# A change to a kernel

A Trainium2 kernel in raw Bass. Each change is traced through the code before it is run; then its result is given, and at the end why.

## The inputs

From the reference program:

~~~python
kernel_name = 'mk_sandwich_d1_jaxref_r8_7c907a'
~~~

The reference program's inputs, by name, type and shape:

~~~text
L0_attn_x: float32 [16, 512, 128]
L0_attn_w_qkv: float32 [384, 128]
L0_attn_b_qkv: float32 [384]
L0_attn_w_lepe: float32 [128, 1, 3]
L0_attn_b_lepe: float32 [128]
L0_ffn_gate_w: float32 [8, 128]
L0_ffn_gate_b: float32 [8]
L0_ffn_w1: float32 [8, 256, 128]
L0_ffn_b1: float32 [8, 256]
L0_ffn_w3: float32 [8, 256, 128]
L0_ffn_b3: float32 [8, 256]
L0_ffn_w2: float32 [8, 128, 128]
L0_ffn_b2: float32 [8, 128]
L0_ffn_sw1: float32 [256, 128]
L0_ffn_sb1: float32 [256]
L0_ffn_sw3: float32 [256, 128]
L0_ffn_sb3: float32 [256]
L0_ffn_sw2: float32 [128, 128]
L0_ffn_sb2: float32 [128]
~~~

## The kernel

This version passes the check below. Parts that the changes do not touch are left out, as marked.

~~~python
import concourse.bass as bass
from concourse import mybir
from contextlib import ExitStack
F32 = mybir.dt.float32
F32R = mybir.dt.float32r
BF16 = mybir.dt.bfloat16
I32 = mybir.dt.int32
U32 = mybir.dt.uint32
ALU = mybir.AluOpType
ACT = mybir.ActivationFunctionType
AX = mybir.AxisListType
P = 128
B, N, C = 16, 512, 128
H, D = 16, 8
QC = N // P
NE, TOPK, F = 8, 2, 128
EXP_ALL = NE + 1
ALPHA, LIMIT, EPS = 1.702, 7.0, 1e-5
SCALE = 1.0 / (D ** 0.5)
PARTS = 3
ROWS_QK = PARTS * PARTS * D
ROWS_ALL = ROWS_QK + PARTS
QPARTS = 2 * PARTS - 1
HALF = H // 2
# ... lines 25 to 30 stand in the diff
        self.i, self.c = i, c
    def __add__(self, k):
        return Batch(self.i, self.c + k)
    def number(self):
        return self.c if isinstance(self.i, int) else self.i * 2 + self.c
    @property
    def par(self):
        return self.c % 2
    @property
    def live(self):
        return not isinstance(self.i, int) or 0 <= self.c < B
    def done(self, per, extra=0):
        if isinstance(self.i, int):
            return self.c * per + extra
        return self.i * (2 * per) + (self.c * per + extra)
    def done_par(self, per):
        return (self.i + (self.c // 2 + 1)) * per
def due(count):
    return not isinstance(count, int) or count > 0
def attention(nc, x_in, wqkvT, chan, bv, rope_cos, rope_sin, perm, ident, X, load_weights):
    nc.disable_value_cache = True
    es = ExitStack()
    with es:
        def sb(name, shape, dt):
            return es.enter_context(nc.sbuf_tensor(name, shape, dt))
        def sem(name):
            return es.enter_context(nc.semaphore(name))
        WQKV = sb("WQKV", [P, 3 * C], F32)
        PERM = sb("PERM", [P, P], F32)
        IDF = sb("IDF", [P, P], F32)
        IDB = sb("IDB", [P, P], BF16)
        CHAN = sb("CHAN", [P, 7], F32)
        BP1 = sb("BP1", [P, 2], F32)
        BV = sb("BV", [P, C], F32)
        COS = sb("COS", [P, N], F32)
        SIN = sb("SIN", [P, N], F32)
        NHALF = sb("NHALF", [P, QC], F32)
        ST0 = sb("ST0", [P, QC, 6], F32)
        MV0 = sb("MV0", [P, QC, 2], F32)
        VE0 = sb("VE0", [P, QC], F32)
        RS0 = sb("RS0", [P, QC], F32)
        XN = sb("XN", [P, QC, C], F32)
        ST1 = sb("ST1", [P, QC, 6], F32)
# ... lines 74 to 79 stand in the diff
        MX = sb("MX", [P, QC, H], F32)
        MP = sb("MP", [P, 2, QC, PARTS, HALF], BF16)
        MR = sb("MR", [P, 2, QC, HALF], F32)
        XT = sb("XT", [P, 2, N], F32)
        EXQ = sb("EXQ", [P, 2, N], F32)
        EL = sb("EL", [P, 2, N], F32)
        ROT = sb("ROT", [P, 2, N], F32)
# ... lines 87 to 92 stand in the diff
        KS = [sb(f"KS{i}", [P, H, N], BF16) for i in range(2)]
        V = [sb(f"V{i}", [P, QC, H, VW], F32) for i in range(2)]
# ... lines 95 to 102 stand in the diff
        consts = sem("consts_loaded")
        passed = sem("passed")
        zeros_set, ones_set, lead = sem("zeros_set"), sem("ones_set"), sem("constants_set")
        x_loaded = [sem(f"x_loaded{i}") for i in range(2)]
        stats0, aggr0, eps0, rstd0, xn_ready = (sem(s) for s in ("stats0", "aggr0", "eps0", "rstd0", "xn_ready"))
        xT_psum, xT_ready = sem("xT_psum"), sem("xT_ready")
        qk_psum = [sem(f"qk_psum{w}") for w in range(2)]
        qk_exp = [sem(f"qk_exp{w}") for w in range(2)]
        qk_min = [sem(f"qk_min{w}") for w in range(2)]
        qk_elu = [sem(f"qk_elu{w}") for w in range(2)]
        rot_psum = [sem(f"rot_psum{w}") for w in range(2)]
        rot_cos = [sem(f"rot_cos{w}") for w in range(2)]
        rot_sin = [sem(f"rot_sin{w}") for w in range(2)]
        rot_sum = [sem(f"rot_sum{w}") for w in range(2)]
        part1 = [sem(f"part1_{w}") for w in range(2)]
        resid = [sem(f"resid{w}") for w in range(2)]
        part2 = [sem(f"part2_{w}") for w in range(2)]
        part3 = [sem(f"part3_{w}") for w in range(2)]
        parts_stored = [sem(f"parts_stored{w}") for w in range(2)]
        stacked = [[sem(f"stacked{p}{h}") for h in range(2)] for p in range(2)]
        s_psum = sem("s_psum")
        s_max = sem("s_max")
        mx_step = [sem(f"max_split_step{h}") for h in range(2)]
        mT_psum = sem("mT_psum")
        mT_ready = sem("mT_ready")
        m_stored = sem("m_stored")
        m_stacked = [[sem(f"m_stacked{p}{h}") for h in range(2)] for p in range(2)]
        st_psum = sem("st_psum")
        st_exp = sem("st_exp")
        pv_done = sem("pv_done")
        ot_ready = sem("ot_ready")
        oT_psum = sem("oT_psum")
        recip = sem("recip")
# ... lines 136 to 145 stand in the diff
        def misc_bank(use):
            return psM[MISC.index(use) % 2]
        READER = {"xT": (2, xT_ready, 1, 1), "mT1": (0, mT_ready, 2, 2), "q": (2, qk_elu[0], 1, 1),
                  "O3": (-1, o_norm, 4, 4), "k": (2, qk_elu[1], 1, 1), "Rq": (2, rot_sin[0], 1, 1),
                  "Rk": (2, rot_sin[1], 1, 1), "O0": (0, o_norm, 4, 1), "lepeT": (-1, y_ready, 1, 1),
                  "mT0": (1, mT_ready, 2, 1), "O1": (0, o_norm, 4, 2), "V": (1, v_ready, 1, 1),
                  "vT": (1, vT_ready, 1, 1), "O2": (0, o_norm, 4, 3)}
        def misc_freed(pe, t, use):
            n = MISC.index(use)
            for back in range(2, 2 * len(MISC), 2):
                turn, m = divmod(n - back, len(MISC))
                of, reader, per, mine = READER[MISC[m]]
                b = t + turn + of
# ... lines 159 to 164 stand in the diff
                    emit(Batch(0, c))
                with eng.Fori(0, (B - 3 - FIRST) // 2) as i:
                    emit(Batch(i, FIRST))
                    emit(Batch(i, FIRST + 1))
                for c in range(B - 3, B + 1):
                    emit(Batch(0, c))
            return loop
        block = es.enter_context(nc.Block())
        @block.sync
        def _(sp):
            def load_x(b):
                if due(before := (b + (-2)).done_par(16)):
                    sp.wait_ge(x_loaded[b.par], before)
                sp.dma_start(X[:, bass.ds(b.number() * QC, QC), :],
                             x_in[bass.ds(b.number() * QC, QC)].rearrange("q p c -> p q c")).then_inc(x_loaded[b.par], 16)
            def iteration(t):
                if (t + 3).live:
# ... lines 182 to 199 left out
            def stack(t, b, hf):
# ... lines 201 to 205 left out
                for w, S in enumerate((QS, KS)):
                    for r in range(PARTS):
                        first = 0 if w else r
                        sp.dma_start(S[b.par][24 * r:24 * r + 24, HALF * hf:HALF * hf + HALF, :],
                                     SCR[w][b.par, HALF * hf:HALF * hf + HALF, first:first + PARTS].rearrange(
                                         "h a d n -> (a d) h n")).then_inc(stacked[b.par][hf], 16)
            def send_max(b, hf):
                sp.wait_ge(mT_ready, b.done(2, hf + 1))
                sp.dma_start(SCM[b.par, hf], MT[:, hf, :]).then_inc(m_stored, 16)
                sp.wait_ge(m_stored, b.done(32, 16 * (hf + 1)))
                sp.dma_start(QS[b.par][ROWS_QK:ROWS_ALL, HALF * hf:HALF * hf + HALF, :],
                             SCM[b.par, hf].rearrange("(a h) n -> a h n", a=PARTS)).then_inc(m_stacked[b.par][hf], 16)
            everywhere(iteration)(sp)
        @block.tensor
        def _(pe):
            pe.wait_ge(consts, 16 * NCONST)
            pe.wait_ge(lead, 3)
            def scores_t(t, h, kc, k):
                if kc == 0 and h % HALF == 0:
                    hf = h // HALF
                    pe.wait_ge(stacked[t.par][hf], t.done_par(LOADS))
                    pe.wait_ge(m_stacked[t.par][hf], t.done_par(16))
                if due(before := t.done(64, k - 1)):
                    pe.wait_ge(st_exp, before)
                nc.tensor.matmul(psST[k % 2][:], KS[t.par][0:ROWS_ALL, h, kc * P:(kc + 1) * P],
                                 QS[t.par][0:ROWS_ALL, h, :], start=True, stop=True).then_inc(st_psum, 1)
# ... lines 232 to 251 stand in the diff
                pe.wait_ge(ot_ready, b.done(4, g + 1))
                m = misc_bank(use)
                for qc in range(QC):
                    last = nc.tensor.transpose(m[:, qc * P:(qc + 1) * P], OT[:, g % 2, qc * P:(qc + 1) * P], IDF[:])
                last.then_inc(oT_psum, 1)
            def misc(t, s):
                nxt, prep, prev = t + 1, t + 2, t + (-1)
                if s == 0 and prep.live:
                    misc_freed(pe, t, "xT")
                    pe.wait_ge(xn_ready, prep.done(1, 1))
                    m = misc_bank("xT")
                    for qc in range(QC):
                        last = nc.tensor.transpose(m[:, qc * P:(qc + 1) * P], XN[:, qc, :], IDF[:])
                    last.then_inc(xT_psum, 1)
                if s == 1 and t.live:
                    misc_freed(pe, t, "mT1")
                    max_transposes(t, 1, "mT1")
                if s == 2 and prep.live:
                    misc_freed(pe, t, "q")
                    project(prep, 0, "q")
                if s == 3 and prep.live:
                    misc_freed(pe, t, "k")
                    project(prep, 1, "k")
                if s == 4 and prev.live:
                    misc_freed(pe, t, "O3")
                    out_transposes(prev, 3, "O3")
                if s in (5, 6) and prep.live:
                    w = s - 5
                    use = ("Rq", "Rk")[w]
                    misc_freed(pe, t, use)
                    pe.wait_ge(qk_elu[w], prep.done(1, 1))
                    nc.tensor.matmul(misc_bank(use)[:], PERM[:], EL[:, w, :], start=True, stop=True).then_inc(rot_psum[w], 1)
                if s == 7 and t.live:
                    misc_freed(pe, t, "O0")
# ... lines 286 to 292 stand in the diff
                    last.then_inc(lepeT_psum, 1)
                if s == 9 and nxt.live:
                    misc_freed(pe, t, "mT0")
                    max_transposes(nxt, 0, "mT0")
                if s == 10 and t.live:
                    misc_freed(pe, t, "O1")
                    out_transposes(t, 1, "O1")
                if s == 11 and nxt.live:
                    misc_freed(pe, t, "V")
                    pe.wait_ge(xT_ready, nxt.done(1, 1))
                    m = misc_bank("V")
                    for kc in range(QC):
                        last = nc.tensor.matmul(m[:, kc * P:(kc + 1) * P], XT[:, nxt.par, kc * P:(kc + 1) * P],
                                                WQKV[:, 2 * C:3 * C], start=True, stop=True)
                    last.then_inc(v_psum, 1)
                if s == 12 and nxt.live:
                    misc_freed(pe, t, "vT")
# ... lines 310 to 325 left out
            def iteration(t):
                nxt, prev = t + 1, t + (-1)
                for s in range(SLOTS):
                    g, kc = divmod(s, QC)
                    for j in range(HG):
                        if t.live:
                            scores_t(t, HG * g + j, kc, 4 * s + j)
                        if nxt.live:
                            scores(nxt, s, j, 4 * s + j)
                        if j == 1:
                            if s == 0 and prev.live:
                                values(prev, SLOTS - 1)
                            if s > 0 and t.live:
                                values(t, s - 1)
                    misc(t, s)
            everywhere(iteration)(pe)
        @block.scalar
        def _(act):
            for dst, src in ((IDF[:], ident), (WQKV[:], wqkvT), (CHAN[:], chan), (PERM[:], perm),
                             (COS[:], rope_cos), (SIN[:], rope_sin), (BV[:], bv.unsqueeze(0).to_broadcast([P, C]))):
                act.dma_start(dst, src).then_inc(consts, 16)
            load_weights(act)
            act.wait_ge(consts, 16 * NCONST)
# ... lines 349 to 361 stand in the diff
                        act.wait_ge(vT_psum, before)
                    nc.scalar.activation(XT[:, prep.par, :], misc_bank("xT")[:], ACT.Copy).then_inc(xT_ready, 1)
                if s == 2 and t.live:
                    copy_max(t, 1, "mT1")
                if s in (3, 4) and prep.live:
                    w = s - 3
                    act.wait_ge(qk_psum[w], prep.done(1, 1))
                    if due(before := prep.done(1, 0)):
                        act.wait_ge(qk_elu[w], before)
                    nc.scalar.activation(EXQ[:, w, :], misc_bank("qk"[w])[:], ACT.Exp,
                                         bias=CHAN[:, w:w + 1]).then_inc(qk_exp[w], 1)
                if s in (8, 9) and prep.live:
                    w = s - 8
                    act.wait_ge(rot_sum[w], prep.done(1, 1))
                    if due(before := prep.done(16 * (PARTS if w else QPARTS), 0)):
                        act.wait_ge(parts_stored[w], before)
                    nc.scalar.activation(PT[:, w, 0, :], ROT[:, w, :], ACT.Copy).then_inc(part1[w], 1)
                if s in (10, 11) and prep.live:
                    w = s - 10
                    act.wait_ge(resid[w], prep.done(1, 1))
                    nc.scalar.activation(PT[:, w, 1, :], RES[:, w, :], ACT.Copy).then_inc(part2[w], 1)
                if s == 10 and nxt.live:
# ... lines 384 to 391 stand in the diff
                    act.wait_ge(vT_ready, nxt.done(1, 1))
                    if due(before := (nxt + (-2)).done(1, 1)):
                        act.wait_ge(lepeT_psum, before)
                    nc.scalar.activation(LP[:, nxt.par, :], VT[:, 1:N + 1], ACT.Identity,
                                         bias=CHAN[:, 6:7], scale=CHAN[:, 4:5]).then_inc(lepe_mid, 1)
            def copy_max(b, hf, use):
                act.wait_ge(mT_psum, b.done(2, hf + 1))
                if due(before := b.done(32, 16 * (hf + 1) - 32)):
                    act.wait_ge(m_stored, before)
                nc.scalar.activation(MT[:, hf, :], misc_bank(use)[0:PARTS * HALF, 0:N // 2].bitcast(BF16),
                                     ACT.Copy).then_inc(mT_ready, 1)
            def iteration(t):
                for s in range(SLOTS):
                    for j in range(HG):
                        if t.live:
                            k = 4 * s + j
                            act.wait_ge(st_psum, t.done(64, k + 1))
# ... lines 409 to 416 left out
        def _(dve):
            nc.vector.memset(VT[:], 0.0)
            for p in range(2):
                last = nc.vector.memset(V[p][:], 0.0)
            last.then_inc(zeros_set, 1)
            dve.wait_ge(zeros_set, 1)
            for p in range(2):
                last = nc.vector.memset(V[p][:, :, :, D:D + 1], 1.0)
# ... lines 425 to 427 left out
            nc.vector.tensor_scalar(BP1[:], CHAN[:, 0:2], 1.0, None, ALU.add).then_inc(lead, 1)
            dve.wait_ge(lead, 3)
            def elu(b, w):
# ... lines 431 to 437 left out
                nc.vector.scalar_tensor_tensor(out=EL[:, w, :], in0=misc_bank("qk"[w])[:], scalar=BP1[:, w:w + 1],
                                               in1=EXQ[:, w, :], op0=ALU.add, op1=ALU.max).then_inc(qk_elu[w], 1)
            def normalise(b, g, use):
                m = misc_bank(use)[:].rearrange("p (q j v) -> p q j v", q=QC, j=HG)
# ... lines 442 to 446 left out
                if g == 0:
                    if due(before := b.done(1, -1)):
                        dve.wait_ge(z_ready, before)
                y = Y[:, b.par, :, g * HG * D:(g + 1) * HG * D].rearrange("p q (j d) -> p q j d", j=HG)
                nc.vector.tensor_tensor(y, m[:, :, :, 0:D], REC[:].unsqueeze(3).to_broadcast([P, QC, HG, D]),
                                        ALU.mult).then_inc(o_norm, 1)
            def extra(t, s, j):
                nxt, prep, prev, far = t + 1, t + 2, t + (-1), t + 3
# ... lines 455 to 458 left out
                if s in (6, 7) and j == 1 and prep.live:
# ... lines 460 to 463 left out
                    nc.vector.tensor_tensor(RES[:, w, :], misc_bank(("Rq", "Rk")[w])[:], SIN[:],
                                            ALU.mult).then_inc(rot_sin[w], 1)
                if s == 8 and j == 1 and t.live:
                    normalise(t, 0, "O0")
                if s == 9 and j == 1 and prev.live:
                    dve.wait_ge(lepeT_psum, prev.done(1, 1))
                    dve.wait_ge(o_norm, prev.done(4, 4))
                    nc.vector.tensor_tensor(Y[:, prev.par], misc_bank("lepeT")[:].rearrange("p (q c) -> p q c", q=QC),
                                            Y[:, prev.par],
                                            ALU.add).then_inc(y_ready, 1)
                if s == 11 and j == 1 and t.live:
                    normalise(t, 1, "O1")
                if s == 12 and j == 3 and nxt.live:
                    dve.wait_ge(v_psum, nxt.done(1, 1))
                    if due(before := (nxt + (-1)).done(16, 0)):
                        dve.wait_ge(pv_done, before)
                    nc.vector.tensor_tensor(
                        V[nxt.par][:, :, :, 0:D],
# ... lines 482 to 528 stand in the diff
                    for qc in range(QC):
                        last = nc.vector.tensor_scalar(XN[:, qc, :], X[:, far.number() * QC + qc, :], MV0[:, qc, 0:1],
                                                       RS0[:, qc:qc + 1], ALU.subtract, ALU.mult)
                    last.then_inc(xn_ready, 1)
            def iteration(t):
                nxt = t + 1
                for s in range(SLOTS):
                    for j in range(HG):
                        if nxt.live:
                            k = 4 * s + j
                            dve.wait_ge(s_psum, nxt.done(64, k + 1))
# ... lines 540 to 546 stand in the diff
        @block.gpsimd
        def _(pool):
            for p in range(2):
                nc.gpsimd.memset(KS[p][64:96, :, :], 1.0).then_inc(ones_set, 1)
                pool.wait_ge(ones_set, p + 1)
            nc.gpsimd.memset(NHALF[:], -0.5).then_inc(lead, 1)
            pool.wait_ge(consts, 16 * NCONST)
            pool.wait_ge(lead, 3)
            def split_max(b, hf):
                m = MX[:, :, HALF * hf:HALF * hf + HALF]
                n = [MP[:, hf, :, a, :] for a in range(PARTS)]
                r = MR[:, hf]
                pool.wait_ge(s_max, b.done(64, 32 * (hf + 1)))
                if due(before := b.done(2, hf - 1)):
                    pool.wait_ge(mT_psum, before)
                pool.sem_inc(passed, 1)
                step = mx_step[hf]
                nc.gpsimd.tensor_scalar(n[0], m, -1.0, 0.0, ALU.mult, ALU.add).then_inc(step, 1)
                pool.wait_ge(step, b.done(5, 1))
                nc.gpsimd.tensor_tensor(r, m, n[0], ALU.add).then_inc(step, 1)
                pool.wait_ge(step, b.done(5, 2))
                pool.sem_inc(passed, 1)
                nc.gpsimd.tensor_scalar(n[1], r, -1.0, 0.0, ALU.mult, ALU.add).then_inc(step, 1)
                pool.wait_ge(step, b.done(5, 3))
                nc.gpsimd.tensor_tensor(r, r, n[1], ALU.add).then_inc(step, 1)
                pool.wait_ge(step, b.done(5, 4))
                pool.sem_inc(passed, 1)
                nc.gpsimd.tensor_scalar(n[2], r, -1.0, 0.0, ALU.mult, ALU.add).then_inc(step, 1)
            def rsqrt(b, MV, VE, RS, aggr, eps, rstd, free):
                pool.wait_ge(aggr, b.done(1, 1))
                pool.sem_inc(passed, 1)
                nc.gpsimd.tensor_scalar(VE[:], MV[:, :, 1], 1.0, EPS, ALU.mult, ALU.add).then_inc(eps, 1)
                pool.wait_ge(eps, b.done(1, 1))
# ... lines 580 to 589 stand in the diff
                        if due(before := prep.done(1, 0)):
                            pool.wait_ge(resid[w], before)
                        nc.gpsimd.tensor_tensor(ROT[:, w, :], EL[:, w, :], COS[:], ALU.mult).then_inc(rot_cos[w], 1)
                    for w in range(2):
                        pool.wait_ge(rot_cos[w], prep.done(1, 1))
                        pool.wait_ge(rot_sin[w], prep.done(1, 1))
                        nc.gpsimd.tensor_tensor(ROT[:, w, :], ROT[:, w, :], RES[:, w, :], ALU.add).then_inc(rot_sum[w], 1)
                if nxt.live:
                    split_max(nxt, 0)
                for w in range(2):
                    if prep.live:
                        pool.wait_ge(part1[w], prep.done(1, 1))
                        nc.gpsimd.tensor_tensor(RES[:, w, :], ROT[:, w, :], PT[:, w, 0, :], ALU.subtract).then_inc(resid[w], 1)
                    if w == 0 and prev.live:
                        rsqrt(prev, MV1, VE1, RS1, aggr1, eps1, rstd1, z_ready)
                if prep.live:
                    for w in range(2):
# ... lines 607 to 617 stand in the diff
    with es:
        def sb(name, shape, dt):
            return es.enter_context(nc.sbuf_tensor(name, shape, dt))
        def sem(name):
            return es.enter_context(nc.semaphore(name))
        LAG = 3
        HA_BUFS = 3
        WH = [sb(f"WH{m}", [P, EXP_ALL, 2, F], F32R) for m in range(2)]
        WL = [sb(f"WL{m}", [P, EXP_ALL, 2, F], F32R) for m in range(2)]
        GH = sb("GH", [P, NE], F32R)
        GL = sb("GL", [P, NE], F32R)
        GW = sb("GW", [P, NE], F32)
        GB = sb("GB", [P, NE], F32)
        IDF = sb("IDFB", [P, P], F32)
        IOTA = sb("IOTA", [P, NE], F32)
        BIAS = sb("BIAS", [P, 2, 2, EXP_ALL], F32)
        BD = sb("BD", [EXP_ALL, C], F32)
        NHALF = sb("NHALFB", [P, QC], F32)
# ... lines 636 to 666 left out
        Z = sb("ZB", [P, QC, C], F32)
        OUT = sb("OUT", [P, 2, QC, C], F32)
        RING = 6
        psH = [es.enter_context(nc.psum_tensor(f"psH{i}", [P, N], F32)) for i in range(RING)]
        psY = es.enter_context(nc.psum_tensor("psY", [P, N], F32))
        psX = es.enter_context(nc.psum_tensor("psX", [P, N], F32))
        consts, ready = sem("constsB_loaded"), sem("gate_split")
        split = sem("weights_split")
        passed = sem("passedB")
        iota_done, wh_ready = sem("iota_done"), sem("weights_high")
        stats2, aggr2, eps2, rstd2, xn_ready = (sem(s) for s in ("stats2", "aggr2", "eps2", "rstd2", "xn2_ready"))
        stats3, aggr3, eps3, rstd3, z_ready = (sem(s) for s in ("stats3", "aggr3", "eps3", "rstd3", "z3_ready"))
# ... lines 679 to 706 left out
        block = es.enter_context(nc.Block())
# ... lines 708 to 722 left out
        def _(pe):
# ... lines 724 to 754 left out
            def prepare(b, s):
                if s == 2:
                    pe.wait_ge(xn_ready, b.done(1, 1))
# ... lines 758 to 762 left out
                if s == 4:
                    pe.wait_ge(xh_ready, b.done(1, 1))
                    pe.wait_ge(xl_ready, b.done(1, 1))
                    for qc in range(QC):
                        o = psX[:, qc * NE:(qc + 1) * NE]
                        for n, (xx, ww) in enumerate(((XH, GH), (XL, GH), (XH, GL))):
# ... lines 769 to 793 left out
        def _(act):
            act.wait_ge(consts, 16 * NCONST)
            act.wait_ge(weights, 16 * 3)
            nc.scalar.activation(GH[:], GW[:], ACT.Copy).then_inc(wh_ready, 1)
            def prepare(b, s):
                if s == 2:
# ... lines 800 to 802 left out
                    nc.scalar.activation(XH[:, b.par, :], psX[:], ACT.Copy).then_inc(xh_ready, 1)
# ... lines 804 to 806 left out
                if s == EXP_ALL:
# ... lines 808 to 810 left out
                    nc.scalar.activation(CWT[:, b.par, :], psX[0:EXP_ALL, :], ACT.Copy).then_inc(cwT_ready, 1)
# ... lines 812 to 829 left out
            def weigh(b, e):
                act.wait_ge(y_psum, b.done(EXP_ALL, e + 1))
                if e == 0:
                    act.wait_ge(gate_step, b.done(GATE_STEPS, GATE_STEPS))
                    if due(before := b.done(1, -1)):
                        act.wait_ge(z_ready, before)
# ... lines 836 to 838 left out
                for qc in range(QC):
                    to = ACC[:, b.par, qc, :] if e == 0 else YW[:, e % 2, qc, :]
                    last = nc.scalar.activation(to, psY[:, qc * C:(qc + 1) * C], ACT.Copy, scale=CW[:, b.par, qc, e:e + 1])
                last.then_inc(y_read, 1)
            def iteration(t):
                nxt, prev = t + 1, t + (-1)
                for e in range(EXP_ALL):
                    if not t.live and nxt.live:
                        for m, W in enumerate((W1, W3)):
                            last = nc.scalar.activation(WH[m][:, e], W[:, e].rearrange("p (f g) -> p g f", g=2), ACT.Copy)
# ... lines 849 to 870 left out
        def _(dve):
# ... lines 872 to 877 left out
            nc.vector.tensor_tensor(GL[:], GW[:], GH[:].bitcast(F32), ALU.subtract).then_inc(ready, 1)
            def split_weights(e):
                dve.wait_ge(wh_ready, 2 + e)
                for m, W in enumerate((W1, W3)):
                    nc.vector.tensor_tensor(WL[m][:, e], W[:, e].rearrange("p (f g) -> p g f", g=2),
                                            WH[m][:, e].bitcast(F32), ALU.subtract)
                nc.vector.tensor_scalar(W2[:, e], W2[:, e], 0.5, None, ALU.mult).then_inc(split, 1)
            def prepare(b, s):
                def step(n):
                    dve.wait_ge(gate_step, b.done(GATE_STEPS, n))
                if s == (0, 0):
                    for qc in range(QC):
                        last = nc.vector.bn_stats(ST2[:, qc, :], X[:, b.number() * QC + qc, :])
                    last.then_inc(stats2, 1)
                if s == (0, 2):
                    dve.wait_ge(stats2, b.done(1, 1))
                    dve.sem_inc(passed, 1)
# ... lines 895 to 897 left out
                if s == (1, 4):
                    dve.wait_ge(rstd2, b.done(1, 1))
                    for qc in range(QC):
                        last = nc.vector.tensor_scalar(XN[:, qc, :], X[:, b.number() * QC + qc, :], MV2[:, qc, 0:1],
                                                       RS2[:, qc:qc + 1], ALU.subtract, ALU.mult)
                    last.then_inc(xn_ready, 1)
                if s == (3, 1):
                    dve.wait_ge(xh_ready, b.done(1, 1))
                    nc.vector.tensor_tensor(XL[:, b.par, :], psX[:], XH[:, b.par, :].bitcast(F32),
                                            ALU.subtract).then_inc(xl_ready, 1)
                lg = psX[:, 0:QC * NE].rearrange("p (q e) -> p q e", q=QC)
                if s == (4, 3):
                    dve.wait_ge(logits_psum, b.done(1, 1))
                    nc.vector.tensor_reduce(out=GM[:], in_=lg, axis=AX.X, op=ALU.max).then_inc(gate_step, 1)
                if s == (4, 4):
                    step(1)
                    nc.vector.tensor_tensor(GE[:], lg, GM[:].to_broadcast([P, QC, NE]), ALU.subtract).then_inc(gate_step, 1)
                if s == (5, 3):
                    dve.wait_ge(gate_exp, b.done(1, 1))
                    nc.vector.tensor_reduce(out=GS[:], in_=GE[:], axis=AX.X, op=ALU.add).then_inc(gate_step, 1)
# ... lines 918 to 920 left out
                if s == (6, 0):
                    step(4)
                    nc.vector.tensor_tensor(SC[:], GE[:], GR[:].to_broadcast([P, QC, NE]), ALU.mult).then_inc(gate_step, 1)
                if s == (6, 1):
                    step(5)
                    nc.vector.tensor_tensor(BI[:], SC[:], GB[:].unsqueeze(1).to_broadcast([P, QC, NE]),
                                            ALU.add).then_inc(gate_step, 1)
                if s == (6, 2):
                    dve.wait_ge(gate_step, b.done(GATE_STEPS, 6))
                    dve.sem_inc(passed, 1)
# ... lines 931 to 933 left out
                if s == (6, 3):
                    dve.wait_ge(gate_step, b.done(GATE_STEPS, 7))
                    dve.sem_inc(passed, 1)
# ... lines 937 to 948 left out
                if s == (7, 1):
                    step(10)
                    nc.vector.tensor_tensor(PICK[:, 0], PICK[:, 0], PICK[:, 1], ALU.add).then_inc(gate_step, 1)
                if s == (7, 2):
# ... lines 953 to 955 left out
                    nc.vector.tensor_tensor(CW[:, b.par, :, 0:NE], PICK[:, 0], SC[:], ALU.mult).then_inc(gate_step, 1)
            def products(b, e, gl):
# ... lines 958 to 963 left out
                nc.vector.scalar_tensor_tensor(out=T[:, (b.par + e) % 2, :], in0=psH[(4 * e + 2 * gl + 1) % RING][:],
                                               scalar=BIAS[:, 1, gl, e:e + 1], in1=A1[:, (b.par + e) % 2, gl, :],
                                               op0=ALU.add, op1=ALU.mult).then_inc(gl_ready, 1)
# ... lines 967 to 974 left out
            def gated(b, e):
# ... lines 976 to 978 left out
                nc.vector.scalar_tensor_tensor(out=GT[:, (b.par + e) % 2, :], in0=TH[:, (b.par + e) % 2, :], scalar=1.0, in1=G[:, (b.par + e) % 2, :],
                                               op0=ALU.add, op1=ALU.mult).then_inc(gate_done, 1)
            def complete(b):
                dve.wait_ge(y_psum, b.done(EXP_ALL, EXP_ALL))
                dve.wait_ge(summed, b.done(SUMS, SUMS))
                nc.vector.tensor_tensor(ACC[:, b.par], psY[:].rearrange("p (q c) -> p q c", q=QC), ACC[:, b.par],
                                        ALU.add).then_inc(y_read, 1)
            def finish(b, s):
# ... lines 987 to 991 left out
                if s == (3, 0):
                    dve.wait_ge(stats3, b.done(1, 1))
                    dve.sem_inc(passed, 1)
# ... lines 995 to 997 left out
                if s == (4, 2):
# ... lines 999 to 1001 left out
                    for qc in range(QC):
                        last = nc.vector.tensor_scalar(Z[:, qc, :], ACC[:, b.par, qc, :], MV3[:, qc, 0:1],
                                                       RS3[:, qc:qc + 1], ALU.subtract, ALU.mult)
                    last.then_inc(z_ready, 1)
# ... lines 1006 to 1031 left out
        def _(pool):
# ... lines 1033 to 1035 left out
            def rsqrt(b, MV, VE, RS, aggr, eps, rstd, free):
                pool.wait_ge(aggr, b.done(1, 1))
                pool.sem_inc(passed, 1)
                nc.gpsimd.tensor_scalar(VE[:], MV[:, :, 1], 1.0, EPS, ALU.mult, ALU.add).then_inc(eps, 1)
                pool.wait_ge(eps, b.done(1, 1))
                if due(before := b.done(1, 0)):
                    pool.wait_ge(free, before)
                nc.gpsimd.tensor_tensor(RS[:], VE[:], NHALF[:], ALU.pow).then_inc(rstd, 1)
            def add(b, e):
# ... lines 1045 to 1047 left out
                nc.gpsimd.tensor_tensor(ACC[:, b.par], ACC[:, b.par], YW[:, e % 2], ALU.add).then_inc(summed, 1)
            def act_out(b, e):
# ... lines 1050 to 1053 left out
                nc.gpsimd.tensor_tensor(HA[:, e % HA_BUFS, :], GT[:, (b.par + e) % 2, :], L[:, (b.par + e) % 2, :], ALU.mult).then_inc(ha_ready, 1)
            def iteration(t):
                nxt, prev = t + 1, t + (-1)
                for e in range(EXP_ALL):
# ... lines 1058 to 1061 left out
                    if e < LAG - 1 and prev.live:
                        add(prev, EXP_ALL - LAG + e)
                    if e > LAG and t.live:
                        add(t, e - LAG)
                    if e == 0 and nxt.live:
                        rsqrt(nxt, MV2, VE2, RS2, aggr2, eps2, rstd2, xn_ready)
                    if e == 3 and prev.live:
                        rsqrt(prev, MV3, VE3, RS3, aggr3, eps3, rstd3, z_ready)
                    if e == 5 and prev.live:
                        pool.wait_ge(z_ready, prev.done(1, 1))
                        if due(before := (prev + (-2)).done_par(16)):
                            pool.wait_ge(stored[prev.par], before)
                        nc.gpsimd.tensor_tensor(OUT[:, prev.par], X[:, bass.ds(prev.number() * QC, QC), :], Z[:],
                                                ALU.add).then_inc(x2_ready, 1)
            everywhere(iteration)(pool)
def build(nc, x, wqkvT, chan, bv, cos, sin, perm, ident, gate_wT, gate_b, w1T, w3T, w2T, hb, b2, out):
    ctx = ExitStack()
    with ctx:
        def sb(name, shape):
            return ctx.enter_context(nc.sbuf_tensor(name, shape, F32))
        X = sb("X", [P, B * QC, C])
# ... lines 1083 to 1085 left out
        weights = ctx.enter_context(nc.semaphore("weights_loaded"))
# ... lines 1087 to 1089 left out
        attention(nc, x, wqkvT, chan, bv, cos, sin, perm, ident, X, load_weights)
        experts(nc, gate_wT, gate_b, W1, W3, W2, weights, hb, b2, ident, X, out)
# ... lines 1092 to 1136 left out
~~~

## The check

Each version is built for the chip and then run in the instruction-level simulator with its race detector on. The run must end, and the outputs must be finite and agree with the reference within bounds. A version can fail by a data race, a semaphore race, a deadlock, NaN or inf, wrong values, a read of memory that it has not written, or a refusal by the build. The simulator fills memory that was never written with NaN and refuses most reads of bytes that still belong to an earlier tile. The race detector takes semaphore waits and drains, with what follows from them, as order. Queue order serves between TensorE's matmuls and transposes, except in the row-tile case below; on another engine it does not order a compute instruction's write after an earlier compute instruction's read, whatever the distance. It also counts as data races, when nothing orders them, two engines on one PSUM bank and 32-partition quadrant, reads included; two matmuls from different row tiles of one tiling mode into one bank and quadrant; and two Pool instructions in which different Q7 cores both read or both write the same 16 partitions, the cores being counted from each operand's start partition. A wait on an engine's compute instruction covers its earlier compute instructions. Most reads of SBUF or PSUM bytes last written under another tensor's name are refused, padding included.

## Change 1, to the kernel above

~~~diff
--- before.py
+++ after.py
@@ -25,6 +25,8 @@
 HG = 4
 VW = 32
 FIRST = 3
+S_BANKS = 3
+TILES = H * QC
 SLOTS = H
 class Batch:
     def __init__(self, i, c):
@@ -74,6 +76,7 @@
         MV1 = sb("MV1", [P, QC, 2], F32)
         VE1 = sb("VE1", [P, QC], F32)
         RS1 = sb("RS1", [P, QC], F32)
+        SH1 = sb("SH1", [P, QC], F32)
         Y = sb("Y", [P, 2, QC, C], F32)
         Z = sb("Z", [P, QC, C], F32)
         REC = sb("REC", [P, QC, HG], F32)
@@ -87,6 +90,7 @@
         RES = sb("RES", [P, 2, N], F32)
         PT = sb("PT", [P, 2, PARTS, N], BF16)
         VT = sb("VT", [P, N + 2], F32)
+        TAP = sb("TAP", [P, N], F32)
         LP = sb("LP", [P, 2, N], F32)
         MT = sb("MT", [PARTS * HALF, 2, N], BF16)
         QS = [sb(f"QS{i}", [P, H, N], BF16) for i in range(2)]
@@ -95,8 +99,8 @@
         PR = sb("PR", [P, 2, HG, N], F32)
         OT = sb("OT", [P, 2, N], F32)
         psST = [es.enter_context(nc.psum_tensor(f"psST{i}", [P, N], F32)) for i in range(2)]
-        psS = [es.enter_context(nc.psum_tensor(f"psS{i}", [P, N], F32)) for i in range(2)]
-        psPV = [es.enter_context(nc.psum_tensor(f"psPV{i}", [P, N], F32)) for i in range(2)]
+        psS = [es.enter_context(nc.psum_tensor(f"psS{i}", [P, N], F32)) for i in range(S_BANKS)]
+        psPV = es.enter_context(nc.psum_tensor("psPV", [P, N], F32))
         psM = [es.enter_context(nc.psum_tensor(f"psM{i}", [P, N], F32)) for i in range(2)]
         SCR = [nc.dram_tensor(f"scratch_parts{w}", [2, H, QPARTS, D, N], BF16, kind="Internal").ap() for w in range(2)]
         SCM = nc.dram_tensor("scratch_max", [2, 2, PARTS * HALF, N], BF16, kind="Internal").ap()
@@ -136,10 +140,11 @@
         o_norm = sem("o_norm")
         v_psum, v_ready = sem("v_psum"), sem("v_ready")
         vT_psum, vT_ready = sem("vT_psum"), sem("vT_ready")
-        lepe_mid, lepe_left, lepe_ready = sem("lepe_mid"), sem("lepe_left"), sem("lepe_ready")
+        lepe_mid = sem("lepe_mid")
+        tap_ready, tap_added = sem("tap_ready"), sem("tap_added")
         lepeT_psum, y_ready = sem("lepeT_psum"), sem("y_ready")
-        stats1, aggr1, eps1, rstd1, z_ready, x1_ready = (
-            sem(s) for s in ("stats1", "aggr1", "eps1", "rstd1", "z_ready", "x1_ready"))
+        stats1, aggr1, eps1, rstd1, shift1, z_ready, x1_ready = (
+            sem(s) for s in ("stats1", "aggr1", "eps1", "rstd1", "shift1", "z_ready", "x1_ready"))
         NCONST = 7
         LOADS = 3 * 16 * 2
         MISC = ["xT", "mT1", "q", "k", "O3", "Rq", "Rk", "O0", "lepeT", "mT0", "O1", "V", "vT", "O2"]
@@ -159,6 +164,10 @@
                 if b.live:
                     pe.wait_ge(reader, b.done(per, mine))
                     return
+        def s_bank(k):
+            return psS[1 if k == TILES - 1 else k % S_BANKS]
+        def s_before(k):
+            return {0: -4, 1: -1, 2: -2, TILES - 1: TILES - 3}.get(k, k - S_BANKS)
         def everywhere(emit):
             def loop(eng):
                 for c in range(-3, FIRST):
@@ -232,20 +241,20 @@
             def scores(b, h, qc, k):
                 if qc == 0 and h % HALF == 0:
                     pe.wait_ge(stacked[b.par][h // HALF], b.done_par(LOADS))
-                if due(before := b.done(64, k - 1)):
+                if due(before := b.done(TILES, s_before(k) + 1)):
                     pe.wait_ge(s_max, before)
-                nc.tensor.matmul(psS[k % 2][:], QS[b.par][0:ROWS_QK, h, qc * P:(qc + 1) * P],
+                nc.tensor.matmul(s_bank(k)[:], QS[b.par][0:ROWS_QK, h, qc * P:(qc + 1) * P],
                                  KS[b.par][0:ROWS_QK, h, :], start=True, stop=True).then_inc(s_psum, 1)
             def values(b, s):
                 g, kc = divmod(s, QC)
                 if s == 0:
                     pe.wait_ge(v_ready, b.done(1, 1))
                 if kc == 0:
-                    if due(before := b.done(4, g - 1)):
+                    if due(before := b.done(4, g)):
                         pe.wait_ge(ot_ready, before)
                 pe.wait_ge(st_exp, b.done(64, 4 * s + 4))
                 for j in range(HG):
-                    last = nc.tensor.matmul(psPV[g % 2][VW * j:VW * j + VW, :], V[b.par][:, kc, HG * g + j, :],
+                    last = nc.tensor.matmul(psPV[VW * j:VW * j + VW, :], V[b.par][:, kc, HG * g + j, :],
                                             PR[:, s % 2, j, :], start=(kc == 0), stop=(kc == QC - 1))
                 last.then_inc(pv_done, 1)
             def out_transposes(b, g, use):
@@ -286,7 +295,7 @@
                     out_transposes(t, 0, "O0")
                 if s == 8 and prev.live:
                     misc_freed(pe, t, "lepeT")
-                    pe.wait_ge(lepe_ready, prev.done(1, 1))
+                    pe.wait_ge(tap_added, prev.done(2, 2))
                     m = misc_bank("lepeT")
                     for qc in range(QC):
                         last = nc.tensor.transpose(m[:, qc * P:(qc + 1) * P], LP[:, prev.par, qc * P:(qc + 1) * P], IDF[:])
@@ -349,13 +358,13 @@
             act.wait_ge(lead, 3)
             def extra(t, s):
                 nxt, prep, prev = t + 1, t + 2, t + (-1)
-                if s in (1, 5, 9, 13):
-                    b, g = (prev, 3) if s == 1 else (t, s // 4 - 1)
+                if s in (0, 4, 8, 12):
+                    b, g = (prev, 3) if s == 0 else (t, s // 4 - 1)
                     if b.live:
                         act.wait_ge(pv_done, b.done(16, 4 * g + 4))
                         if due(before := b.done(4, g - 1)):
                             act.wait_ge(oT_psum, before)
-                        nc.scalar.activation(OT[:, g % 2, :], psPV[g % 2][:], ACT.Copy).then_inc(ot_ready, 1)
+                        nc.scalar.activation(OT[:, g % 2, :], psPV[:], ACT.Copy).then_inc(ot_ready, 1)
                 if s == 1 and prep.live:
                     act.wait_ge(xT_psum, prep.done(1, 1))
                     if due(before := (prep + (-2)).done(1, 1)):
@@ -384,8 +393,8 @@
                     copy_max(nxt, 0, "mT0")
                 if s == 13 and nxt.live:
                     act.wait_ge(vT_psum, nxt.done(1, 1))
-                    if due(before := nxt.done(1, 0)):
-                        act.wait_ge(lepe_ready, before)
+                    if due(before := nxt.done(2, 0)):
+                        act.wait_ge(tap_added, before)
                     nc.scalar.activation(VT[:, 1:N + 1], misc_bank("vT")[:], ACT.Identity,
                                          bias=CHAN[:, 2:3]).then_inc(vT_ready, 1)
                 if s == 14 and nxt.live:
@@ -482,47 +491,31 @@
                         misc_bank("V")[:].rearrange("p (q h d) -> p q h d", q=QC, h=H),
                         BV[:].rearrange("p (h d) -> p h d", h=H).unsqueeze(1).to_broadcast([P, QC, H, D]),
                         ALU.add).then_inc(v_ready, 1)
-                if s == 15 and j == 2 and nxt.live:
-                    dve.wait_ge(lepe_mid, nxt.done(1, 1))
-                    nc.vector.scalar_tensor_tensor(out=LP[:, nxt.par, :], in0=VT[:, 0:N], scalar=CHAN[:, 3:4],
-                                                   in1=LP[:, nxt.par, :], op0=ALU.mult, op1=ALU.add).then_inc(lepe_left, 1)
-                if s == 0 and j == 1 and t.live:
-                    dve.wait_ge(lepe_left, t.done(1, 1))
-                    nc.vector.scalar_tensor_tensor(out=LP[:, t.par, :], in0=VT[:, 2:N + 2], scalar=CHAN[:, 5:6],
-                                                   in1=LP[:, t.par, :], op0=ALU.mult, op1=ALU.add).then_inc(lepe_ready, 1)
                 if s == 15 and j == 1 and t.live:
                     normalise(t, 2, "O2")
-                if s == 9 and j == 3 and prev.live:
+                if s == 10 and j == 1 and prev.live:
                     dve.wait_ge(y_ready, prev.done(1, 1))
                     for qc in range(QC):
                         last = nc.vector.bn_stats(ST1[:, qc, :], Y[:, prev.par, qc, :])
                     last.then_inc(stats1, 1)
-                if s == 10 and j == 1 and prev.live:
+                if s == 11 and j == 3 and prev.live:
                     dve.wait_ge(stats1, prev.done(1, 1))
                     dve.sem_inc(passed, 1)
                     for qc in range(QC):
                         last = nc.vector.bn_aggr(MV1[:, qc, :], ST1[:, qc, :])
                     last.then_inc(aggr1, 1)
-                if s == 12 and j == 1 and prev.live:
-                    dve.wait_ge(rstd1, prev.done(1, 1))
-                    if due(before := prev.done(1, 0)):
-                        dve.wait_ge(x1_ready, before)
-                    for qc in range(QC):
-                        last = nc.vector.tensor_scalar(Z[:, qc, :], Y[:, prev.par, qc, :], MV1[:, qc, 0:1], RS1[:, qc:qc + 1],
-                                                       ALU.subtract, ALU.mult)
-                    last.then_inc(z_ready, 1)
-                if s == 13 and j == 1 and far.live:
+                if s == 2 and j == 1 and far.live:
                     dve.wait_ge(x_loaded[far.par], far.done_par(16))
                     for qc in range(QC):
                         last = nc.vector.bn_stats(ST0[:, qc, :], X[:, far.number() * QC + qc, :])
                     last.then_inc(stats0, 1)
-                if s == 13 and j == 3 and far.live:
+                if s == 3 and j == 2 and far.live:
                     dve.wait_ge(stats0, far.done(1, 1))
                     dve.sem_inc(passed, 1)
                     for qc in range(QC):
                         last = nc.vector.bn_aggr(MV0[:, qc, :], ST0[:, qc, :])
                     last.then_inc(aggr0, 1)
-                if s == 15 and j == 0 and far.live:
+                if s == 13 and j == 2 and far.live:
                     dve.wait_ge(rstd0, far.done(1, 1))
                     if due(before := far.done(1, 0)):
                         dve.wait_ge(xT_psum, before)
@@ -540,7 +533,7 @@
                             if s % HALF == 0 and j == 0:
                                 if due(before := nxt.done(5, 0)):
                                     dve.wait_ge(mx_step[s // HALF], before)
-                            nc.vector.tensor_reduce(out=MX[:, j, s:s + 1], in_=psS[k % 2][:], axis=AX.X,
+                            nc.vector.tensor_reduce(out=MX[:, j, s:s + 1], in_=s_bank(k)[:], axis=AX.X,
                                                     op=ALU.max).then_inc(s_max, 1)
                         extra(t, s, j)
             everywhere(iteration)(dve)
@@ -580,10 +573,24 @@
                 if due(before := b.done(1, 0)):
                     pool.wait_ge(free, before)
                 nc.gpsimd.tensor_tensor(RS[:], VE[:], NHALF[:], ALU.pow).then_inc(rstd, 1)
+            def lepe(b):
+                pool.wait_ge(lepe_mid, b.done(1, 1))
+                for tap, (first, w) in enumerate(((0, 3), (2, 5))):
+                    if due(before := b.done(2, tap)):
+                        pool.wait_ge(tap_added, before)
+                    pool.sem_inc(passed, 1)
+                    nc.gpsimd.tensor_scalar(TAP[:], VT[:, first:first + N], CHAN[:, w:w + 1], 0.0, ALU.mult,
+                                            ALU.add).then_inc(tap_ready, 1)
+                    pool.wait_ge(tap_ready, b.done(2, tap + 1))
+                    nc.gpsimd.tensor_tensor(LP[:, b.par, :], LP[:, b.par, :], TAP[:], ALU.add).then_inc(tap_added, 1)
             def iteration(t):
                 nxt, prep, prev, far = t + 1, t + 2, t + (-1), t + 3
                 if t.live:
                     split_max(t, 1)
+                if far.live:
+                    rsqrt(far, MV0, VE0, RS0, aggr0, eps0, rstd0, xn_ready)
+                if t.live:
+                    lepe(t)
                 if prep.live:
                     for w in range(2):
                         pool.wait_ge(qk_elu[w], prep.done(1, 1))
@@ -607,11 +614,23 @@
                         pool.wait_ge(part2[w], prep.done(1, 1))
                         nc.gpsimd.tensor_tensor(PT[:, w, 2, :], RES[:, w, :], PT[:, w, 1, :], ALU.subtract).then_inc(part3[w], 1)
                 if prev.live:
+                    pool.wait_ge(rstd1, prev.done(1, 1))
+                    nc.gpsimd.tensor_tensor(SH1[:], MV1[:, :, 0], RS1[:], ALU.mult).then_inc(shift1, 1)
+                    pool.wait_ge(shift1, prev.done(2, 1))
+                    pool.sem_inc(passed, 1)
+                    nc.gpsimd.tensor_scalar(SH1[:], SH1[:], -1.0, 0.0, ALU.mult, ALU.add).then_inc(shift1, 1)
+                    pool.wait_ge(shift1, prev.done(2, 2))
+                    if due(before := prev.done(1, 0)):
+                        pool.wait_ge(x1_ready, before)
+                    pool.wait_ge(y_ready, prev.done(1, 1))
+                    pool.sem_inc(passed, 1)
+                    for qc in range(QC):
+                        last = nc.gpsimd.tensor_scalar(Z[:, qc, :], Y[:, prev.par, qc, :], RS1[:, qc:qc + 1],
+                                                       SH1[:, qc:qc + 1], ALU.mult, ALU.add)
+                    last.then_inc(z_ready, 1)
                     pool.wait_ge(z_ready, prev.done(1, 1))
                     x = X[:, bass.ds(prev.number() * QC, QC), :]
                     nc.gpsimd.tensor_tensor(x, x, Z[:], ALU.add).then_inc(x1_ready, 1)
-                if far.live:
-                    rsqrt(far, MV0, VE0, RS0, aggr0, eps0, rstd0, xn_ready)
             everywhere(iteration)(pool)
 def experts(nc, gate_wT, gate_b, W1, W3, W2, weights, HB, B2, ident, X, out):
     es = ExitStack()
~~~

### Trace

1. The diff, in order:
   - S_BANKS=3 and TILES=64 are added.
   - SH1 [P,4] F32 and TAP [P,512] F32 are added.
   - psS grows from 2 to 3 tensors and psPV shrinks from 2 to 1.
   - Semaphores lepe_left and lepe_ready go; tap_ready, tap_added and shift1 arrive.
   - s_bank and s_before are added; `scores` and the DVE reduce use them.
   - `values` waits ot_ready one group earlier.
   - The OT copies move to slots 0, 4, 8, 12.
   - Both lepe taps move from DVE to Pool.
   - stats1, aggr1, stats0, aggr0 and the XN step change slots.
   - Z moves from DVE to Pool through SH1.
   - rsqrt(far) moves to the front of Pool's iteration.

2. PSUM: 2 psST + 3 psS + 1 psPV + 2 psM = 8 banks of 2 KiB, exactly the 16 KiB per partition. SBUF grows by 16 + 2048 bytes per partition, which is small.

3. Is the ring of psS right? k=0,1,2 use banks 0,1,2; k=3 uses bank 0 and waits for tile 0; k=62 uses bank 2 and waits for tile 59. k=63 is moved to bank 1, last used by tile 61, and `TILES - 3` is 61. In the next batch k=0 (bank 0) needs tile 60, offset -4; k=1 (bank 1) needs tile 63, offset -1; k=2 (bank 2) needs tile 62, offset -2. The waits are s_max >= 64b + offset + 1, for k=0 64b-3, which is tile 60 finished. DVE reads through the same `s_bank(k)`. Each wait is no tighter than the old k-2 rule, so no cycle appears here.

4. Does the single psPV deadlock or race? values(t,4) issues in PE slot 5 and waits ot_ready >= 4t+1. ACT makes that copy in extra(t,4), waiting pv_done 16t+4, which values(t,3) posts in PE slot 4 at j=1. Up to there PE needs st_exp of 64t+16 (tile k=17), whose exps ACT finished in slot 3. Group 0 of t waits 4t, the copy of prev group 3 in slot 0, which needs values(prev,15) in PE slot 0. OT slots: the group 3 copy waits oT_psum 4b+2, the O1 transpose from slot 10. The group 1 copy waits 4b, posted by O3 in slot 4. It drains in every case.

5. Lepe on Pool. Tap 0 uses VT[0:512] with CHAN column 3, tap 1 uses VT[2:514] with column 5, the same products as the removed DVE lines. TAP is written whole before it is read under tap_ready 2b+1 and 2b+2. Tap 1 waits tap_added >= 2b+1 before TAP is rewritten, which also orders the second LP add after the first. The VT borders were zeroed before lead 3, which Pool awaits. ACT rewrites VT for nxt only at tap_added >= 2·nxt, meaning both taps of t. PE transposes LP at 2·prev+2. No gap here.

6. Far statistics. DVE stats0 at slot 2 and aggr0 at slot 3 feed rsqrt(far) on Pool after split_max(t,1); rstd0 is awaited at slot 13. MV0 is next rewritten after DVE has already waited rstd0, so Pool's reads of MV0 are covered. The place of load_x in SP's iteration is in lines left out; the printed first condition of that iteration is `(t + 3).live`, so nothing printed shows a cycle.

7. Pool's Z. SH1 = mean·RS1 then negated, and Z = Y·RS1 + SH1 equals (Y-mean)·RS1. shift1 waits 2b+1 and 2b+2 order the in-place write. Z waits x1_ready b, and Y is covered by y_ready. Operands are SBUF only, legal for GpSimd. The SH1 and RS1 rewrites come after Pool's own z_ready wait. Values are right.

8. What did the removed DVE block carry? It held `dve.wait_ge(rstd1, prev.done(1, 1))`, which ordered Pool's read `MV[:, :, 1]` before DVE's next `bn_aggr(MV1...)`. DVE also used to be the engine reading the mean; now Pool reads `MV1[:, :, 0]` for SH1. What orders DVE's next write of MV1 after these two Pool reads? The bn_aggr itself waits only on stats1, DVE's own semaphore.

9. Test a middle trip, t=5. Pool reads MV1 for batch 4 in iteration 5. DVE rewrites it in iteration 6, slot 11, j=3. Before that, in slot 8, DVE waits mx_step[1] >= 5·7 = 35, whose last increment is split_max(6,1), at the start of Pool's iteration 6. A wait on that covers Pool's earlier instructions, so it is ordered.

10. Test t=15, with nxt=16 dead. DVE rewrites MV1 for batch 14; Pool's reads for batch 13 sit in iteration 14. No mx_step wait runs. But normalise(15,0,"O0") in slot 8 waits z_ready >= 15-1 = 14, meaning Z for batches 0..13 is done, which comes after SH1 of batch 13. This closes too.

11. Test t=16, which the final `range(B - 3, B + 1)` reaches. prev=15 is live; t, nxt, prep and far are dead. DVE rewrites MV1 for batch 15 in slot 11. Pool's reads for batch 14 are in iteration 15: rsqrt(prev=14) and the SH1 product. In iteration 16 DVE meets no mx_step wait (nxt dead) and no g==0 normalise (t dead). What remains is normalise(15,3), the Y add on lepeT_psum >= 16 and o_norm >= 64, stats on y_ready, and aggr on stats1.

12. Could one of those lead back to Pool indirectly? lepeT_psum 16 follows PE's wait tap_added >= 32, posted by lepe(15) in Pool's iteration 15. Pool program order there is split_max(15,1), lepe(15), then rsqrt(14), then SH1. The increment precedes both MV1 reads, so it does not cover them. O3 depends on ot_ready, then pv_done and st_exp; misc_freed for O3 lands on o_norm of O1, and for lepeT on o_norm of O3. None reaches rstd1, shift1 or z_ready of batch 14. In normalise the lines 442 to 446 are left out; the printed z_ready wait is restricted to g == 0.

13. The accesses: Pool reads MV1 [P,4,2] on columns 0 and 1, DVE writes the same bytes, different engines, no wait between them. In time Pool likely finishes first, so values would come out right, but between these two engines the detector takes only waits and drains, with what follows from them, as order.

14. Weighing: psS, psPV, the lepe taps and Z itself close. The one open place is MV1 in the drain iteration t=16: the removed rstd1 wait leaves Pool's reads for batch 14 unordered against DVE's bn_aggr for batch 15. It does not depend on the schedule. The forecast is a data race.

Verdict before the run: it fails with a data race (chance of passing: 12 in 100).

### Result

The version failed with a data race.

~~~text
RaceCondition: Single-core race (core 0)
WRITE(MV1) without proper synchronization with prior op READ(MV1) which is Pool instruction #519, but this WRITE is only synchronized with Pool instructions through #518.
Prior Instruction I-11407 :  PL TensorScalarPtr out=[dt.float32@VE1_set:[[4, 128], [1, 4]]] in=[dt.float32@MV1_set+1:[[8, 128], [2, 4]], 1, 0.00001] op0=AluOpType.mult reverse0=False op1=AluOpType.add reverse1=False apply_transpose=False is_tensor_scalar_addr=False is_scalar_tensor_tensor=False is_tensor_tensor_scan=False negate_second_output=False  update:S[eps1]++1
Current Instruction I-10371 : DVE BNStatsAggregate out=[dt.float32@MV1_set:[[8, 128], [1, 2]]] in=[dt.float32@ST1_set:[[24, 128], [1, 6]]] 
~~~

## Trying a fix

Steps 11 and 12 found it: Pool #519, I-11407, reads MV1 into VE1 in rsqrt(14); DVE's bn_aggr I-10371 rewrites MV1, ordered only through #518, the last add of lepe(15). The wait must also cover the unreported MV1 read by the SH1 product.

~~~diff
--- before.py
+++ after.py
@@ -501,4 +501,6 @@
                 if s == 11 and j == 3 and prev.live:
                     dve.wait_ge(stats1, prev.done(1, 1))
+                    if due(before := prev.done(2, -1)):
+                        dve.wait_ge(shift1, before)
                     dve.sem_inc(passed, 1)
                     for qc in range(QC):
~~~

For batch b the count 2b-1 is the first shift1 increment of batch b-1, posted by the last MV1 reader; it covers the earlier rsqrt read too. Batch 0 gives -1 and skips the wait. The next increment is ordered by Pool's own shift1 wait, so no semaphore race arises. Pool posts this count one iteration before DVE needs it, without awaiting the new aggr1, so no cycle appears. A second fault hidden in left-out lines is the remaining risk. Chance of passing: 88 in 100.

The patched version passed the check.

The run confirms that the `shift1` wait closes the reported race, and the check found no second fault; the patched version was not run on a chip. It cures the fault: the counted increment comes from the product that reads MV1 last, so both Pool reads are covered. Up to t=15 other waits already gave this order, so only the last drain iteration gains any, and the change stays whole. The printed lines show no other place to mend.

## Why change 1 failed

Before the change, DVE's `dve.wait_ge(rstd1, prev.done(1, 1))` covered Pool's variance read, and DVE itself read the mean. The rule is the check's: between Pool and DVE only waits and drains, with what follows from them, count as order. The Trainium skill's architecture overview says engines run independently and unsynchronised access is a real hazard. A chip therefore has the hazard too; neither version was run on one.

The trace in hindsight. Steps 8 to 12 decided it, and they hold: the removed wait, the closures of t=5 and t=15, and the gap at t=16. Step 6 rested on the left-out SP lines, and step 12 left normalise's unseen lines open; the pass with one added wait fits the gap step 12 names. Step 13's remark that Pool likely finishes first is a guess no run settles. The pass of the patched version supports the closures of psS, psPV, the taps and Z in the simulator.

To carry over. When a consumer moves to another engine, list what its removed waits ordered, including the producer's next overwrite of the inputs. Recheck that overwrite in the last drain iterations, where waits guarded by dead batches no longer run.
